# A change to a kernel

A Trainium2 kernel in raw Bass. Each change is traced through the code before it is run; then its result is given, and at the end why.

## The inputs

From the reference program:

~~~python
kernel_name = 'mk_gnn_resnorm_d1_gnn_r32_52b116'
_drawn_inputs = setup_inputs
def setup_inputs(seed: int=0):
    np.random.seed(seed)
    _w = jnp.asarray
    def _rec_inputs():
        import jax
        import jax.numpy as jnp
        _gk = jax.random.key(seed)
        x = -0.000202 + 1 * jax.random.normal(jax.random.fold_in(_gk, 1), (50000, 128), jnp.float32)
        src = jax.random.randint(jax.random.fold_in(_gk, 2), (50000,), 0, 50000, jnp.int32)
        dst = jax.random.randint(jax.random.fold_in(_gk, 3), (50000,), 0, 50000, jnp.int32)
        _o = jnp.argsort(dst, stable=True)
        src = src[_o]
        dst = dst[_o]
        edge_attr_16 = 0.000254156 + 0.999948 * jax.random.normal(jax.random.fold_in(_gk, 11), (50000, 16), jnp.float32)
        return (x, src, dst, edge_attr_16)
    x, src, dst, edge_attr_16 = _rec_inputs()
    def _L0_gnn_setup():
        import jax, jax.numpy as jnp
        import numpy as np
        N = 50000
        E = 25000
        D = 128
        DE = 16
        key = jax.random.key(seed)
        ks = jax.random.split(key, 12)
        def lin(k, fan_in, fan_out):
            bound = 1.0 / np.sqrt(fan_in)
            kw, kb = jax.random.split(k)
            W = jax.random.uniform(kw, (fan_in, fan_out), jnp.float32, -bound, bound)
            b = jax.random.uniform(kb, (fan_out,), jnp.float32, -bound, bound)
            return (W, b)
        x = jax.random.normal(ks[0], (N, D), jnp.float32)
        edge_index = jax.random.randint(ks[1], (2, E), 0, N, jnp.int64)
        edge_attr = jax.random.normal(ks[2], (E, DE), jnp.float32)
        eW1, eb1 = lin(ks[3], 2 * D + DE, D)
        eW2, eb2 = lin(ks[4], D, D)
        nW1, nb1 = lin(ks[5], 2 * D, D)
        nW2, nb2 = lin(ks[6], D, D)
        return {'x': x, 'edge_index': edge_index, 'edge_attr': edge_attr, 'eW1': eW1, 'eb1': eb1, 'eW2': eW2, 'eb2': eb2, 'nW1': nW1, 'nb1': nb1, 'nW2': nW2, 'nb2': nb2}
    _L0_gnn_all = _L0_gnn_setup()
    _L0_gnn_in = {k: v for k, v in _L0_gnn_all.items() if k in ('eW1', 'eb1', 'eW2', 'eb2', 'nW1', 'nb1', 'nW2', 'nb2')}
    del _L0_gnn_all
    return {'x': x, 'src': src, 'dst': dst, 'edge_attr_16': edge_attr_16, 'L0_gnn_eW1': _L0_gnn_in['eW1'], 'L0_gnn_eb1': _L0_gnn_in['eb1'], 'L0_gnn_eW2': _L0_gnn_in['eW2'], 'L0_gnn_eb2': _L0_gnn_in['eb2'], 'L0_gnn_nW1': _L0_gnn_in['nW1'], 'L0_gnn_nb1': _L0_gnn_in['nb1'], 'L0_gnn_nW2': _L0_gnn_in['nW2'], 'L0_gnn_nb2': _L0_gnn_in['nb2']}
def setup_inputs(seed=0):
    import zlib
    import numpy as np
    out = dict(_drawn_inputs(seed))
    spreads = {}
    factors = {'edge_attr_16': 8.0,
     'L0_gnn_eW1': 8.0,
     'L0_gnn_eb1': 23.045,
     'L0_gnn_eW2': 7.953,
     'L0_gnn_eb2': 54.405,
     'L0_gnn_nb1': 8.0,
     'L0_gnn_nb2': 3.605}
    for name, (base, spread) in spreads.items():
        noise = np.random.default_rng([zlib.crc32(name.encode()), seed]).standard_normal(out[name].shape)
        drawn = base * np.exp(spread * noise) if base else spread * noise
        out[name] = jnp.asarray(drawn.astype(out[name].dtype))
    for name, factor in factors.items():
        out[name] = (out[name] * factor).astype(out[name].dtype)
    return out
~~~

## The kernel

This version passes the check below. Parts that the changes do not touch are left out, as marked.

~~~python
from contextlib import ExitStack
import concourse.bass as bass
from concourse import mybir
P = 128
D = 128
TILES = 4
GROUP = TILES * P
WINDOW = 2 * P
EPS = 1e-5
BUCKET = 80
SLOTS = P
BUCKETS_IN_BLOCK = 8
NODE_ROWS = BUCKET * BUCKETS_IN_BLOCK // P
BLOCK = P * NODE_ROWS
BLOCK_ROWS = SLOTS * BUCKETS_IN_BLOCK
HALF = BLOCK // 2
ROW = D + 4
FINE = 5
BANK = 512
CHUNK = 14
F32 = mybir.dt.float32
F16 = mybir.dt.float16
I32 = mybir.dt.int32
ALU = mybir.AluOpType
ACT = mybir.ActivationFunctionType
AX = mybir.AxisListType
X_SRC = 26
WINDOWS = 3
ROWS_IN = 3
ATTR = 3
Q = 8
LEAD = X_SRC + 2
SLOTS_IN = 3
X_IN = 3
Y = 4
HOLD = 11
HOLD_FROM, HOLD_EVERY = 20, 6
FILL = 8
ADDED_TILES = 31
def padded_edges(E):
    return (E + GROUP - 1) // GROUP * GROUP
def gnn_kernel(nc, E, x, xxT, src_all, src_idx, dst_idx, dst_g, attrT, w1s, w1d, w1a, eb1, w2, eb2, nw1a, nb1, nw1b, nw2, nb2,
               out):
    N = x.shape[0]
    DE = attrT.shape[0]
    GROUPS = dst_g.shape[0]
    COLS = GROUPS * TILES
    BUCKETS = N // BUCKET
    BLOCKS = N // BLOCK
    LAST_P = N - BLOCKS * BLOCK
    NODE_BLOCKS = BLOCKS + 1
    PADS = GROUPS * GROUP - E
    EDGE_TILES = (E + P - 1) // P
    TABLE_BLOCKS = (BLOCK * NODE_BLOCKS // BUCKET + PADS + BUCKETS_IN_BLOCK - 1) // BUCKETS_IN_BLOCK
    COARSES = BUCKETS // FINE
    BANK_COLS = COLS // 4
    ALL = COLS + GROUP
    SPLIT = BANK
    assert BUCKETS * BUCKET == N and LAST_P == BUCKET and COARSES * FINE == BUCKETS and COARSES <= P
    assert HOLD + X_IN <= BLOCKS and HOLD_FROM + HOLD * HOLD_EVERY <= GROUPS
    assert BANK_COLS * 4 == COLS and BANK_COLS * FINE <= BANK and COLS % CHUNK == 0 and GROUPS <= P
    table = nc.dram_tensor("table", (TABLE_BLOCKS * BLOCK_ROWS, ROW), F32, kind="Internal").ap()
    edges_dram = nc.dram_tensor("edges_dram", (GROUPS, 3 * GROUP), F16, kind="Internal").ap()
    own_dram = nc.dram_tensor("own_dram", (1, 3 * GROUP), F16, kind="Internal").ap()
    first_dram = nc.dram_tensor("first_dram", (GROUPS, TILES), I32, kind="Internal").ap()
    rows_dram = nc.dram_tensor("rows_dram", (P, COLS), I32, kind="Internal").ap()
    q_dram = nc.dram_tensor("q_dram", (P, D), F32, kind="Internal").ap()
    with ExitStack() as ctx:
        def sb(name, shape, dt=F32):
            return ctx.enter_context(nc.sbuf_tensor(name, shape, dt))
        def sem(name):
            return ctx.enter_context(nc.semaphore(name))
        psum = [ctx.enter_context(nc.psum_tensor(f"psum{i}", [P, 2 * SPLIT], F32)) for i in range(4)]
        bank = [psum[i // 2][:, i % 2 * BANK:(i % 2 + 1) * BANK] for i in range(8)]
        p_src, p_dst, p_h, p_m = bank[0], bank[1], bank[2], bank[3]
        p_q = bank[4:6]
        p_look = [bank[6 + s][:, 0:TILES * FINE] for s in range(2)]
        p_count, p_fit = bank[0:4], bank[6][0:1, 0:P]
        w_src, w_dst, w_e2, w_self, w_agg, w_out = (
            sb(n, [P, D]) for n in ("w_src", "w_dst", "w_e2", "w_self", "w_agg", "w_out"))
        w_attr = sb("w_attr", [DE, D])
        b_e1, b_e2, b_n1 = sb("b_e1", [P, 1]), sb("b_e2", [P, 1]), sb("b_n1", [P, 1])
# ... lines 83 to 87 left out
        local_ids = sb("local_ids", [P, BUCKET])
        first_row = sb("first_row", [1, COLS], I32)
        idx_src, idx_dst = sb("idx_src", [P, COLS], I32), sb("idx_dst", [P, COLS], I32)
# ... lines 91 to 93 left out
        is_fine = sb("is_fine", [P, COLS, FINE], F16)
        before_tile = sb("before_tile", [P, FINE, COLS + 1], F16)
        ring = sb("ring", [P, X_SRC * TILES * D])
        x_src = [ring[:, s * TILES * D:(s + 1) * TILES * D] for s in range(X_SRC)]
# ... lines 98 to 103 left out
        is_coarseT = [sb(f"is_coarseT{s}", [P, GROUP], F16) for s in range(2)]
        same = sb("same", [P, TILES, P], F16)
        hit, look = sb("hit", [P, TILES, FINE]), sb("look", [P, TILES])
        xsT = [sb(f"xsT{s}", [P, GROUP]) for s in range(2)]
        xdT = [sb(f"xdT{s}", [P, GROUP]) for s in range(2)]
        hT = [sb(f"hT{s}", [P, GROUP]) for s in range(2)]
# ... lines 110 to 114 left out
        with ExitStack() as plan:
            def tmp(name, shape, dt=F32):
                return plan.enter_context(nc.sbuf_tensor(name, shape, dt))
# ... lines 118 to 131 left out
            reach, fullest = tmp("reach", [GROUPS, TILES]), tmp("fullest", [P, 1])
            worst, worst_all, fits = tmp("worst", [P, 1]), tmp("worst_all", [1, 1]), tmp("fits", [1, 1])
            edges_b, own_b = tmp("edges_b", [GROUPS, 3, GROUP], F16), tmp("own_b", [1, 3, GROUP], F16)
        hold = [sb(f"hold{s}", [P, 2 * BLOCK]) for s in range(HOLD)]
        def carve(tile, at, count, size):
            return [tile[:, at + s * size:at + (s + 1) * size] for s in range(count)], at + count * size
        slots_in, at = carve(ring, 0, SLOTS_IN, BUCKETS_IN_BLOCK * ROW)
        xx_in, at = carve(ring, at, X_IN, 2 * BLOCK)
        owner, at = carve(ring, at, 3, BLOCK)
        base, at = carve(ring, at, 3, BLOCK)
        uT, at = carve(ring, at, 2, BLOCK)
        slots_in = [a.rearrange("p (b c) -> p b c", c=ROW) for a in slots_in]
        owner = [a.rearrange("p (b n) -> p b n", n=BUCKET) for a in owner]
        y, _ = carve(qs, 0, Y, BLOCK)
        y_out, at = carve(windows, 0, 3, BLOCK)
        stats, at = carve(windows, at, Y, NODE_ROWS * 6)
        moments, at = carve(windows, at, Y, NODE_ROWS * 2)
        var_eps, at = carve(windows, at, Y, NODE_ROWS)
        rstd, at = carve(windows, at, Y, NODE_ROWS)
        shift, at = carve(windows, at, Y, NODE_ROWS)
# ... lines 152 to 162 left out
        s_rows_out, s_row1, s_q_out, s_window_clear = (
            sem(n) for n in ("s_rows_out", "s_row1", "s_q_out", "s_window_clear"))
        s_added = [sem(f"s_added{s}") for s in range((COLS + ADDED_TILES - 1) // ADDED_TILES)]
        s_gathered = [sem(f"s_gathered{s}") for s in range(X_SRC)]
        s_window = [sem(f"s_window{s}") for s in range(WINDOWS)]
        s_dst_gathered = [sem(f"s_dst_gathered{s}") for s in range(WINDOWS)]
        s_edges = [sem(f"s_edges{s}") for s in range(ROWS_IN)]
# ... lines 170 to 175 left out
        s_is_coarseT, s_in_tile, s_in_tile_row, s_look_mm, s_hit, s_look, s_pos = (
            sem(n) for n in ("s_is_coarseT", "s_in_tile", "s_in_tile_row", "s_look_mm", "s_hit", "s_look", "s_pos"))
        s_slots_in = [sem(f"s_slots_in{s}") for s in range(SLOTS_IN)]
        s_xx_in = [sem(f"s_xx_in{s}") for s in range(X_IN)]
        s_hold = sem("s_hold")
        s_out = [sem(f"s_out{s}") for s in range(3)]
        s_owner, s_u_mm, s_uT, s_upd_mm, s_half_n2, s_base, s_y = (
            sem(n) for n in ("s_owner", "s_u_mm", "s_uT", "s_upd_mm", "s_half_n2", "s_base", "s_y"))
        s_stats, s_moments, s_var_eps, s_rstd, s_shift, s_y_out = (
            sem(n) for n in ("s_stats", "s_moments", "s_var_eps", "s_rstd", "s_shift", "s_y_out"))
        WEIGHT_LOADS = 11
        FILL_BLOCKS = [(b, min(FILL, NODE_BLOCKS - b)) for b in range(0, NODE_BLOCKS, FILL)]
        def wait(eng, s, value):
            if value > 0:
                eng.wait_ge(s, value)
        def loads_in(slot_count, b):
            return 16 * (b // slot_count + 1)
        def tiles_of(g):
            return max(0, min(TILES, EDGE_TILES - g * TILES))
        def tiles_before(g, slots):
            return sum(tiles_of(h) for h in range(g % slots, g, slots))
        def x_and_xT(b):
            p, r, _ = node_shape(b)
            both = hold[b] if b < HOLD else xx_in[(b - HOLD) % X_IN]
            return both[0:p, 0:r * D], both[:, BLOCK:BLOCK + p * r]
        def wait_xx(eng, b):
            if b < HOLD:
                eng.wait_ge(s_hold, 16 * HOLD)
            else:
                eng.wait_ge(s_xx_in[(b - HOLD) % X_IN], loads_in(X_IN, b - HOLD))
        def node_shape(b):
            return (P, NODE_ROWS, BUCKETS_IN_BLOCK) if b < BLOCKS else (LAST_P, 1, 1)
        def rows_of(ap, b):
            p, r, _ = node_shape(b)
            return ap[b * BLOCK:b * BLOCK + p * r, :].rearrange("(p r) d -> p (r d)", p=p)
        def slot_rows(b, n):
            return table[b * BLOCK_ROWS:(b + n) * BLOCK_ROWS, :].rearrange("(k p b) c -> p k (b c)", p=P, b=BUCKETS_IN_BLOCK)
        def by_row(ap, b):
            p, r, _ = node_shape(b)
            if b < BLOCKS:
                return ap[:, :].rearrange("f (r a p) -> f a p r", r=r, a=2)
            return ap[:, 0:p]
        def u_halves(b):
            if b < BLOCKS:
                return [psum[b % 2][:, a * SPLIT:a * SPLIT + HALF] for a in range(2)]
            return [psum[b % 2][:, 0:LAST_P]]
        def u_psum(b):
            if b < BLOCKS:
                return psum[b % 2][:, :].rearrange("f (a n) -> f a n", a=2)[:, :, 0:HALF].rearrange(
                    "f a (p r) -> f a p r", r=NODE_ROWS)
            return psum[b % 2][:, 0:LAST_P]
        block = ctx.enter_context(nc.Block())
        @block.sync
        def _(sp):
            sp.dma_start(idx_src[:], src_idx).then_inc(s_idx_src, 16)
# ... lines 231 to 239 left out
            def load_attr(g):
                if g >= GROUPS:
                    return
                wait(sp, s_h_mm, g - ATTR + 1)
                sp.dma_start(attr[g % ATTR][:], attrT[:, g * GROUP:(g + 1) * GROUP]).then_inc(s_attr[g % ATTR], 16)
            def load_edges(rows, g):
                if g >= GROUPS:
                    return
                wait(sp, s_in_tile_row, g - ROWS_IN + 1)
                sp.dma_start(edges[g % ROWS_IN][:], rows.partition_broadcast(P)).then_inc(s_edges[g % ROWS_IN], 16)
# ... lines 250 to 261 left out
            def load_windows(g):
                if g >= GROUPS:
                    return
                wait(sp, s_dst_turned, g - WINDOWS + 1)
                for t in range(TILES):
                    at = sp.value_load(first_row[0:1, g * TILES + t:g * TILES + t + 1], min_val=0, max_val=N - WINDOW)
                    sp.dma_start(window[g % WINDOWS][:, t, :], x[bass.ds(at, WINDOW), :].rearrange("(p r) d -> p (r d)", p=P)
                                 ).then_inc(s_window[g % WINDOWS], 16)
            def pass_on_gathered(g):
                if g >= GROUPS:
                    return
                wait(sp, s_dst_gathered[g % WINDOWS], (g // WINDOWS + 1) * (16 * TILES))
                sp.sem_inc(s_window[g % WINDOWS], 16 * TILES)
            def load_hold(g):
                b, odd = divmod(g - HOLD_FROM, HOLD_EVERY)
                if odd or not 0 <= b < HOLD:
                    return
                if b == 0:
                    sp.wait_ge(s_fill, 16 * len(FILL_BLOCKS))
                    sp.wait_ge(s_ident, 1)
                    sp.wait_ge(s_iota, 2)
                    sp.wait_ge(s_pos, 1)
                sp.dma_start(hold[b][:], xxT[b]).then_inc(s_hold, 16)
            with sp.If_eq(sp.to_reg(fit), 1):
                for g in range(-3, GROUPS):
                    load_edges(edges_dram[min(g + 3, GROUPS - 1)], g + 3)
                    load_windows(g + 3)
                    if g >= 0:
                        load_attr(g + 3)
                    load_hold(g)
            with sp.Else():
                for g in range(-3, GROUPS):
                    load_edges(own_dram[0], g + 3)
                    pass_on_gathered(g + 3)
                    if g >= 0:
                        load_attr(g + 3)
                    load_hold(g)
            sp.wait_ge(s_src_turned, GROUPS)
            def load_xx(b):
                if b >= NODE_BLOCKS:
                    return
                wait(sp, s_base, b - X_IN + 1 if b >= HOLD + X_IN else 0)
                wait(sp, s_u_mm, b - X_IN + 1 if b >= HOLD + X_IN else 0)
                sp.dma_start(xx_in[(b - HOLD) % X_IN], xxT[b]).then_inc(s_xx_in[(b - HOLD) % X_IN], 16)
            def load_slots(b):
                wait(sp, s_u_mm, b - SLOTS_IN + 1)
                sp.dma_start(slots_in[b % SLOTS_IN].rearrange("p b c -> p (b c)"), slot_rows(b, 1)[:, 0, :]
                             ).then_inc(s_slots_in[b % SLOTS_IN], 16)
            for b in range(HOLD, HOLD + X_IN):
                load_xx(b)
            for s in range(Q):
                sp.wait_ge(s_scattered[s], 16 * sum(tiles_of(g) for g in range(s, GROUPS, Q)))
            for b in range(NODE_BLOCKS):
                if b >= HOLD + X_IN:
                    load_xx(b)
                load_slots(b)
            for s in range(3):
                sp.wait_ge(s_out[s], 16 * ((NODE_BLOCKS - s + 2) // 3))
        @block.gpsimd
        def _(pool):
# ... lines 322 to 326 left out
            def gather(rows, idx, g, t, done):
                pool.indirect_dma_start(
                    rows, None, x[:, :], bass.IndirectOffsetOnAxis(ap=idx[:, g * TILES + t:g * TILES + t + 1], axis=0)
                ).then_inc(done, 16)
            def gather_src(g):
                if g >= GROUPS:
                    return
                wait(pool, s_src_turned, g - X_SRC + 1)
                for t in range(tiles_of(g)):
                    gather(x_src[g % X_SRC][:, t * D:(t + 1) * D], idx_src, g, t, s_gathered[g % X_SRC])
            def gather_dst(g):
                if g >= GROUPS:
                    return
                wait(pool, s_dst_turned, g - WINDOWS + 1)
                for t in range(TILES):
                    gather(window[g % WINDOWS][:, t, 0:D], idx_dst, g, t, s_dst_gathered[g % WINDOWS])
# ... lines 343 to 400 left out
            pool.wait_ge(s_src_turned, GROUPS)
            def node(b):
                p, r, _ = node_shape(b)
                wait_xx(pool, b)
                wait(pool, s_y, b - 2)
                bias = half_n2[0:p, :].unsqueeze(1).to_broadcast([p, r, D])
                v = lambda a: a[0:p, 0:r * D].rearrange("p (r d) -> p r d", r=r)
                pool.tensor_tensor(v(base[b % 3]), v(x_and_xT(b)[0]), bias, ALU.add).then_inc(s_base, 1)
            def node_rstd(b):
                p, r, _ = node_shape(b)
                wait(pool, s_var_eps, b + 1)
                wait(pool, s_y_out, b - Y + 1)
                pool.tensor_tensor(rstd[b % Y][0:p, 0:r], var_eps[b % Y][0:p, 0:r], minus_half[0:p, 0:r],
                                   ALU.pow).then_inc(s_rstd, 1)
# ... lines 415 to 421 left out
        def _(pe):
# ... lines 423 to 435 left out
            def turn_src(g):
                if g >= GROUPS:
                    return
                wait(pe, s_gathered[g % X_SRC], 16 * (tiles_before(g, X_SRC) + tiles_of(g)))
                wait(pe, s_xsT, g)
                for t in range(TILES):
                    last = nc.tensor.transpose(p_src[:, t * P:(t + 1) * P], x_src[g % X_SRC][:, t * D:(t + 1) * D], ident[:])
                last.then_inc(s_src_turned, 1)
# ... lines 444 to 454 left out
            def look_up(g):
                if g >= GROUPS:
                    return
                wait(pe, s_is_coarseT, g + 1)
                wait(pe, s_pos, g - 1)
                for t in range(TILES):
                    last = nc.tensor.matmul(p_look[g % 2][:, t * FINE:(t + 1) * FINE], is_coarseT[g % 2][0:COARSES, t * P:(t + 1) * P],
                                            before_tile[0:COARSES, :, g * TILES + t], start=True, stop=True)
                last.then_inc(s_look_mm, 1)
            def q_mm(g):
                wait(pe, s_mT, g + 1)
                wait(pe, s_q, 2 * (g - 1))
                for t in range(TILES):
                    last = nc.tensor.matmul(p_q[g % 2][:, t * D:(t + 1) * D], mT[g % 2][:, t * P:(t + 1) * P], w_agg[:],
                                            start=True, stop=True)
                last.then_inc(s_q_mm, 1)
# ... lines 471 to 474 left out
            for g in range(GROUPS):
# ... lines 476 to 480 left out
                wait(pe, s_xdT, g + 1)
                nc.tensor.matmul(p_h, w_dst[:], xdT[g % 2][:], start=False, stop=True).then_inc(s_h_mm, 1)
                turn_dst(g + 1)
                turn_src(g + 1)
                if g > 0:
                    q_mm(g - 1)
                look_up(g + 1)
                wait(pe, s_hT, g + 1)
                wait(pe, s_mT, g)
                nc.tensor.matmul(p_m, w_e2[:], hT[g % 2][:], start=True, stop=True).then_inc(s_m_mm, 1)
            q_mm(GROUPS - 1)
            pe.wait_ge(s_q, 2 * GROUPS)
            def u_mm(b):
                p, r, buckets = node_shape(b)
                wait_xx(pe, b)
                wait(pe, s_owner, b + 1)
                wait(pe, s_uT, b - 1)
                u = u_halves(b)
                n = p * r // len(u)
                for a in range(len(u)):
                    nc.tensor.matmul(u[a], w_self[:], x_and_xT(b)[1][:, a * n:(a + 1) * n], start=True, stop=True)
                for k in range(buckets):
                    o = k * BUCKET % n
                    last = nc.tensor.matmul(u[k * BUCKET // n][:, o:o + BUCKET], slots_in[b % SLOTS_IN][:, k, 0:D],
                                            owner[b % 3][:, k, :], start=False, stop=True, skip_group_check=True)
                last.then_inc(s_u_mm, 1)
            def upd_mm(b):
                p, r, _ = node_shape(b)
                wait(pe, s_uT, b + 1)
                wait(pe, s_y, b - 1)
                for j in range(r):
                    last = nc.tensor.matmul(psum[2 + b % 2][0:p, j * D:(j + 1) * D],
                                            uT[b % 2][:, j * p:(j + 1) * p], w_out[:], start=True, stop=True)
                last.then_inc(s_upd_mm, 1)
# ... lines 515 to 520 left out
        def _(act):
# ... lines 522 to 526 left out
            def copy_xd(g):
                if g >= GROUPS:
                    return
                wait(act, s_dst_turned, g + 1)
                wait(act, s_h_mm, g - 1)
                nc.scalar.copy(xdT[g % 2][:], p_dst).then_inc(s_xdT, 1)
            copy_xd(0)
            for g in range(GROUPS):
                wait(act, s_h_mm, g + 1)
                wait(act, s_m_mm, g - 1)
                nc.scalar.activation(hT[g % 2][:], p_h, ACT.Silu, bias=b_e1[:, 0:1]).then_inc(s_hT, 1)
                copy_xd(g + 1)
                wait(act, s_m_mm, g + 1)
                wait(act, s_q_mm, g - 1)
                nc.scalar.activation(mT[g % 2][:], p_m, ACT.Silu, bias=b_e2[:, 0:1]).then_inc(s_mT, 1)
            def silu_u(b):
                wait(act, s_u_mm, b + 1)
                wait(act, s_upd_mm, b - 1)
                nc.scalar.activation(by_row(uT[b % 2], b), u_psum(b), ACT.Silu, bias=b_n1[:, 0:1]).then_inc(s_uT, 1)
            def scale_out(b):
                p, r, _ = node_shape(b)
                wait(act, s_shift, b + 1)
                wait(act, s_out[b % 3], 16 * (b // 3))
                for j in range(r):
                    last = nc.scalar.activation(y_out[b % 3][0:p, j * D:(j + 1) * D], y[b % Y][0:p, j * D:(j + 1) * D],
                                                ACT.Identity, bias=shift[b % Y][0:p, j:j + 1], scale=rstd[b % Y][0:p, j:j + 1])
                last.then_inc(s_y_out, 1)
                act.wait_ge(s_y_out, b + 1)
                act.dma_start(rows_of(out, b), y_out[b % 3][0:p, 0:r * D]).then_inc(s_out[b % 3], 16)
            for b in range(NODE_BLOCKS + 3):
                if b < NODE_BLOCKS:
                    silu_u(b)
                if b >= 3:
                    scale_out(b - 3)
        @block.vector
        def _(dve):
            V = nc.vector
# ... lines 564 to 580 left out
            def quotient(out):
                V.tensor_tensor(out, whole[:], low[:], ALU.subtract).then_inc(s_plan, 1)
# ... lines 583 to 619 left out
            V.tensor_tensor(reach[:], dst_max[:], dst_first[:], ALU.subtract).then_inc(s_plan, 1)
            V.tensor_copy(row_f[:], row_i[:])
            V.tensor_copy(part_f[:], slot_i[:, 0:1])
            V.tensor_copy(local_ids[:], bucket_i[:, 0:BUCKET])
            dve.wait_ge(s_plan, 18)
            V.tensor_reduce(worst[0:GROUPS, :], reach[:], AX.X, ALU.max).then_inc(s_plan, 1)
            V.memset(sums[:, :, 0:1], 0.0)
# ... lines 627 to 691 left out
            def find_pos(g):
                if g >= GROUPS:
                    return
                cols = slice(g * TILES, (g + 1) * TILES)
                wait(dve, s_look_mm, g + 1)
                V.tensor_tensor(hit[:], p_look[g % 2].rearrange("p (t f) -> p t f", f=FINE), is_fine[:, cols, :], ALU.mult
                                ).then_inc(s_hit, 1)
                dve.wait_ge(s_hit, g + 1)
                V.tensor_reduce(look[:], hit[:], AX.X, ALU.add).then_inc(s_look, 1)
# ... lines 701 to 720 left out
            def find_owner(b):
                p, r, buckets = node_shape(b)
                wait(dve, s_slots_in[b % SLOTS_IN], loads_in(SLOTS_IN, b))
                wait(dve, s_u_mm, b - 2)
                ids = slots_in[b % SLOTS_IN][:, 0:buckets, D:D + 1]
                V.tensor_tensor(owner[b % 3][:, 0:buckets, :], local_ids[:].unsqueeze(1).to_broadcast([P, buckets, BUCKET]),
                                ids.to_broadcast([P, buckets, BUCKET]), ALU.is_equal).then_inc(s_owner, 1)
# ... lines 728 to 745 left out
            def shift_of(b):
                p, r, _ = node_shape(b)
                dve.wait_ge(s_rstd, b + 1)
                V.scalar_tensor_tensor(out=shift[b % Y][0:p, 0:r], in0=moments[b % Y][0:p, 0:r, 0], scalar=-1.0,
                                       in1=rstd[b % Y][0:p, 0:r], op0=ALU.mult, op1=ALU.mult).then_inc(s_shift, 1)
            for b in range(2):
                find_owner(b)
            for b in range(NODE_BLOCKS):
                if b + 2 < NODE_BLOCKS:
                    find_owner(b + 2)
                moments_of(b)
                if b > 0:
                    shift_of(b - 1)
            shift_of(NODE_BLOCKS - 1)
def kernel(**inputs):
    import numpy as np
    import concourse.bacc as bacc
    from concourse.bass_utils import run_bass_kernel_spmd
    a = {k: np.asarray(v) for k, v in inputs.items()}
    x, src, dst, attr = a["x"], a["src"], a["dst"], a["edge_attr_16"]
    N, E = x.shape[0], src.shape[0]
    pads = padded_edges(E) - E
    def by_partition(idx):
        return idx.reshape(-1, P).T
    def by_group(idx):
        rows = idx.reshape(-1, GROUP)
        return np.concatenate([rows, np.zeros((P - len(rows), GROUP), idx.dtype)])
    def by_block(x):
        blocks, last = N // BLOCK, N % BLOCK
        both = np.zeros((blocks + 1, P, 2 * BLOCK), x.dtype)
        both[:blocks, :, :BLOCK] = x[:blocks * BLOCK].reshape(blocks, P, BLOCK)
        both[:blocks, :, BLOCK:] = x[:blocks * BLOCK].reshape(blocks, BLOCK, D).transpose(0, 2, 1)
        both[blocks, :last, :D] = x[blocks * BLOCK:]
        both[blocks, :, BLOCK:BLOCK + last] = x[blocks * BLOCK:].T
        return both
    no_node = ((-(-N // BLOCK) * BLOCK) + BUCKET * np.arange(pads)).astype(src.dtype)
    dst_padded = np.concatenate([dst, np.full(pads, N - 1, dst.dtype)])
    src_padded = np.concatenate([src, no_node])
    eW1, nW1 = a["L0_gnn_eW1"], a["L0_gnn_nW1"]
    arrays = {
        "x_d": x, "xxT_d": by_block(x),
        "src_all_d": np.concatenate([by_partition(src_padded), by_group(src_padded)], axis=1),
        "src_idx_d": by_partition(np.concatenate([src, np.zeros(pads, src.dtype)])),
        "dst_idx_d": by_partition(dst_padded), "dst_g_d": dst_padded.reshape(-1, GROUP),
# ... lines 790 to 797 left out
    args = [nc.dram_tensor(k, v.shape, mybir.dt.from_np(v.dtype), kind="ExternalInput").ap() for k, v in arrays.items()]
    out = nc.dram_tensor("out", (N, D), F32, kind="ExternalOutput").ap()
# ... lines 800 to 803 left out
~~~

## The check

Each version is built for the chip and then run in the instruction-level simulator with its race detector on. The run must end, and the outputs must be finite and agree with the reference within bounds. A version can fail by a data race, a semaphore race, a deadlock, NaN or inf, wrong values, a read of memory that it has not written, or a refusal by the build. The simulator fills memory that was never written with NaN and refuses most reads of bytes that still belong to an earlier tile.

## Change 1, to the kernel above

~~~diff
--- before.py
+++ after.py
@@ -30,16 +30,18 @@
 ATTR = 3
 Q = 8
 LEAD = X_SRC + 2
-SLOTS_IN = 3
-X_IN = 3
+SLOTS_IN = 4
+X_IN = 11
+HOLD = 8
+SELF_FROM = 14
+SELF = 2
 Y = 4
-HOLD = 11
-HOLD_FROM, HOLD_EVERY = 20, 6
+ACT_ROWS = 4
 FILL = 8
 ADDED_TILES = 31
 def padded_edges(E):
     return (E + GROUP - 1) // GROUP * GROUP
-def gnn_kernel(nc, E, x, xxT, src_all, src_idx, dst_idx, dst_g, attrT, w1s, w1d, w1a, eb1, w2, eb2, nw1a, nb1, nw1b, nw2, nb2,
+def gnn_kernel(nc, E, x, xT, src_all, src_idx, dst_idx, dst_g, attrT, w1s, w1d, w1a, eb1, w2, eb2, nw1a, nb1, nw1b, nw2, nb2,
                out):
     N = x.shape[0]
     DE = attrT.shape[0]
@@ -57,13 +59,14 @@
     ALL = COLS + GROUP
     SPLIT = BANK
     assert BUCKETS * BUCKET == N and LAST_P == BUCKET and COARSES * FINE == BUCKETS and COARSES <= P
-    assert HOLD + X_IN <= BLOCKS and HOLD_FROM + HOLD * HOLD_EVERY <= GROUPS
+    assert HOLD < X_IN <= BLOCKS and SELF_FROM + NODE_BLOCKS <= GROUPS and SELF_FROM > X_SRC - LEAD + 4
     assert BANK_COLS * 4 == COLS and BANK_COLS * FINE <= BANK and COLS % CHUNK == 0 and GROUPS <= P
     table = nc.dram_tensor("table", (TABLE_BLOCKS * BLOCK_ROWS, ROW), F32, kind="Internal").ap()
     edges_dram = nc.dram_tensor("edges_dram", (GROUPS, 3 * GROUP), F16, kind="Internal").ap()
     own_dram = nc.dram_tensor("own_dram", (1, 3 * GROUP), F16, kind="Internal").ap()
     first_dram = nc.dram_tensor("first_dram", (GROUPS, TILES), I32, kind="Internal").ap()
     rows_dram = nc.dram_tensor("rows_dram", (P, COLS), I32, kind="Internal").ap()
+    u0_dram = nc.dram_tensor("u0_dram", (NODE_BLOCKS, P, BLOCK), F32, kind="Internal").ap()
     q_dram = nc.dram_tensor("q_dram", (P, D), F32, kind="Internal").ap()
     with ExitStack() as ctx:
         def sb(name, shape, dt=F32):
@@ -74,7 +77,7 @@
         bank = [psum[i // 2][:, i % 2 * BANK:(i % 2 + 1) * BANK] for i in range(8)]
         p_src, p_dst, p_h, p_m = bank[0], bank[1], bank[2], bank[3]
         p_q = bank[4:6]
-        p_look = [bank[6 + s][:, 0:TILES * FINE] for s in range(2)]
+        p_look, p_self = bank[6][:, 0:TILES * FINE], bank[7][:, 0:HALF]
         p_count, p_fit = bank[0:4], bank[6][0:1, 0:P]
         w_src, w_dst, w_e2, w_self, w_agg, w_out = (
             sb(n, [P, D]) for n in ("w_src", "w_dst", "w_e2", "w_self", "w_agg", "w_out"))
@@ -132,11 +135,16 @@
             reach, fullest = tmp("reach", [GROUPS, TILES]), tmp("fullest", [P, 1])
             worst, worst_all, fits = tmp("worst", [P, 1]), tmp("worst_all", [1, 1]), tmp("fits", [1, 1])
             edges_b, own_b = tmp("edges_b", [GROUPS, 3, GROUP], F16), tmp("own_b", [1, 3, GROUP], F16)
-        hold = [sb(f"hold{s}", [P, 2 * BLOCK]) for s in range(HOLD)]
+        hold_x = [sb(f"hold_x{s}", [P, BLOCK])[:, :] for s in range(HOLD)]
+        hold_u0 = [sb(f"hold_u0{s}", [P, BLOCK])[:, :] for s in range(HOLD)]
+        xT_in = [sb(f"xT_in{s}", [P, BLOCK]) for s in range(SELF)]
+        u0_out = [sb(f"u0_out{s}", [P, BLOCK]) for s in range(SELF)]
         def carve(tile, at, count, size):
             return [tile[:, at + s * size:at + (s + 1) * size] for s in range(count)], at + count * size
         slots_in, at = carve(ring, 0, SLOTS_IN, BUCKETS_IN_BLOCK * ROW)
-        xx_in, at = carve(ring, at, X_IN, 2 * BLOCK)
+        ring_x, at = carve(ring, at, X_IN - HOLD, BLOCK)
+        ring_u0, at = carve(ring, at, X_IN - HOLD, BLOCK)
+        x_in, u0_in = hold_x + ring_x, hold_u0 + ring_u0
         owner, at = carve(ring, at, 3, BLOCK)
         base, at = carve(ring, at, 3, BLOCK)
         uT, at = carve(ring, at, 2, BLOCK)
@@ -163,7 +171,7 @@
         s_rows_out, s_row1, s_q_out, s_window_clear = (
             sem(n) for n in ("s_rows_out", "s_row1", "s_q_out", "s_window_clear"))
         s_added = [sem(f"s_added{s}") for s in range((COLS + ADDED_TILES - 1) // ADDED_TILES)]
-        s_gathered = [sem(f"s_gathered{s}") for s in range(X_SRC)]
+        s_gathered = [sem(f"s_gathered{s}") for s in range(X_SRC // 2)]
         s_window = [sem(f"s_window{s}") for s in range(WINDOWS)]
         s_dst_gathered = [sem(f"s_dst_gathered{s}") for s in range(WINDOWS)]
         s_edges = [sem(f"s_edges{s}") for s in range(ROWS_IN)]
@@ -176,8 +184,11 @@
         s_is_coarseT, s_in_tile, s_in_tile_row, s_look_mm, s_hit, s_look, s_pos = (
             sem(n) for n in ("s_is_coarseT", "s_in_tile", "s_in_tile_row", "s_look_mm", "s_hit", "s_look", "s_pos"))
         s_slots_in = [sem(f"s_slots_in{s}") for s in range(SLOTS_IN)]
-        s_xx_in = [sem(f"s_xx_in{s}") for s in range(X_IN)]
-        s_hold = sem("s_hold")
+        s_xu_in = [sem(f"s_xu_in{s}") for s in range(X_IN)]
+        s_xT_in = [sem(f"s_xT_in{s}") for s in range(SELF)]
+        s_u0_out = [sem(f"s_u0_out{s}") for s in range(SELF)]
+        s_self_mm, s_u0, s_bits, s_seed, s_y_out_dve = (
+            sem(n) for n in ("s_self_mm", "s_u0", "s_bits", "s_seed", "s_y_out_dve"))
         s_out = [sem(f"s_out{s}") for s in range(3)]
         s_owner, s_u_mm, s_uT, s_upd_mm, s_half_n2, s_base, s_y = (
             sem(n) for n in ("s_owner", "s_u_mm", "s_uT", "s_upd_mm", "s_half_n2", "s_base", "s_y"))
@@ -192,17 +203,20 @@
             return 16 * (b // slot_count + 1)
         def tiles_of(g):
             return max(0, min(TILES, EDGE_TILES - g * TILES))
+        def pair(g):
+            return g // 2 % (X_SRC // 2)
+        def pair_gathered(g):
+            return 16 * sum(tiles_of(h) for h in range(g // 2 * 2 + 2) if pair(h) == pair(g))
         def tiles_before(g, slots):
             return sum(tiles_of(h) for h in range(g % slots, g, slots))
-        def x_and_xT(b):
-            p, r, _ = node_shape(b)
-            both = hold[b] if b < HOLD else xx_in[(b - HOLD) % X_IN]
-            return both[0:p, 0:r * D], both[:, BLOCK:BLOCK + p * r]
-        def wait_xx(eng, b):
-            if b < HOLD:
-                eng.wait_ge(s_hold, 16 * HOLD)
-            else:
-                eng.wait_ge(s_xx_in[(b - HOLD) % X_IN], loads_in(X_IN, b - HOLD))
+        def halves(b):
+            return [slice(a * HALF, (a + 1) * HALF) for a in range(2)] if b < BLOCKS else [slice(0, LAST_P)]
+        def xu_loaded(b):
+            return sum(16 if c < HOLD else 32 for c in range(b % X_IN, b + 1, X_IN))
+        def u0_stored(b):
+            return 16 * sum(1 for c in range(HOLD, b + 1) if c % SELF == b % SELF)
+        def u0_of(b):
+            return hold_u0[b] if b < HOLD else u0_out[b % SELF]
         def node_shape(b):
             return (P, NODE_ROWS, BUCKETS_IN_BLOCK) if b < BLOCKS else (LAST_P, 1, 1)
         def rows_of(ap, b):
@@ -210,10 +224,10 @@
             return ap[b * BLOCK:b * BLOCK + p * r, :].rearrange("(p r) d -> p (r d)", p=p)
         def slot_rows(b, n):
             return table[b * BLOCK_ROWS:(b + n) * BLOCK_ROWS, :].rearrange("(k p b) c -> p k (b c)", p=P, b=BUCKETS_IN_BLOCK)
-        def by_row(ap, b):
+        def by_half(ap, b):
             p, r, _ = node_shape(b)
             if b < BLOCKS:
-                return ap[:, :].rearrange("f (r a p) -> f a p r", r=r, a=2)
+                return ap[:, :].rearrange("f (r a p) -> f a r p", r=r, a=2)
             return ap[:, 0:p]
         def u_halves(b):
             if b < BLOCKS:
@@ -222,8 +236,22 @@
         def u_psum(b):
             if b < BLOCKS:
                 return psum[b % 2][:, :].rearrange("f (a n) -> f a n", a=2)[:, :, 0:HALF].rearrange(
-                    "f a (p r) -> f a p r", r=NODE_ROWS)
+                    "f a (r p) -> f a r p", r=NODE_ROWS)
             return psum[b % 2][:, 0:LAST_P]
+        def u_seed(b):
+            if b < BLOCKS:
+                return psum[b % 2][:, :].rearrange("f (a n) -> f a n", a=2)[:, :, 0:HALF]
+            return psum[b % 2][:, 0:LAST_P]
+        def u0_halves(b):
+            if b < BLOCKS:
+                return u0_in[b % X_IN].rearrange("f (a n) -> f a n", a=2)
+            return u0_in[b % X_IN][:, 0:LAST_P]
+        def u_bucket(b, k):
+            if b < BLOCKS:
+                half, at = divmod(k * BUCKET // NODE_ROWS, P // 2)
+                rows = u_halves(b)[half].rearrange("f (r p) -> f r p", r=NODE_ROWS)
+                return rows[:, :, at:at + BUCKET // NODE_ROWS]
+            return u_halves(b)[0].rearrange("f (p r) -> f r p", r=NODE_ROWS)
         block = ctx.enter_context(nc.Block())
         @block.sync
         def _(sp):
@@ -272,49 +300,69 @@
                     return
                 wait(sp, s_dst_gathered[g % WINDOWS], (g // WINDOWS + 1) * (16 * TILES))
                 sp.sem_inc(s_window[g % WINDOWS], 16 * TILES)
-            def load_hold(g):
-                b, odd = divmod(g - HOLD_FROM, HOLD_EVERY)
-                if odd or not 0 <= b < HOLD:
-                    return
+            def serve_self(g):
+                b = g - SELF_FROM + 2
                 if b == 0:
                     sp.wait_ge(s_fill, 16 * len(FILL_BLOCKS))
                     sp.wait_ge(s_ident, 1)
                     sp.wait_ge(s_iota, 2)
                     sp.wait_ge(s_pos, 1)
-                sp.dma_start(hold[b][:], xxT[b]).then_inc(s_hold, 16)
+                if 0 <= b < NODE_BLOCKS:
+                    wait(sp, s_self_mm, 2 * (b - SELF + 1))
+                    n = halves(b)[-1].stop
+                    sp.dma_start(xT_in[b % SELF][:, 0:n], xT[b][:, 0:n]).then_inc(s_xT_in[b % SELF], 16)
+                if 0 <= b < HOLD:
+                    sp.dma_start(x_in[b], rows_of(x, b)).then_inc(s_xu_in[b], 16)
+                if HOLD <= b - 4 < NODE_BLOCKS:
+                    store_u0(b - 4)
+            def store_u0(b):
+                n = halves(b)[-1].stop
+                sp.wait_ge(s_u0, 2 * b + len(halves(b)))
+                sp.dma_start(u0_dram[b][:, 0:n], u0_out[b % SELF][:, 0:n]).then_inc(s_u0_out[b % SELF], 16)
             with sp.If_eq(sp.to_reg(fit), 1):
                 for g in range(-3, GROUPS):
                     load_edges(edges_dram[min(g + 3, GROUPS - 1)], g + 3)
                     load_windows(g + 3)
                     if g >= 0:
                         load_attr(g + 3)
-                    load_hold(g)
+                    serve_self(g)
             with sp.Else():
                 for g in range(-3, GROUPS):
                     load_edges(own_dram[0], g + 3)
                     pass_on_gathered(g + 3)
                     if g >= 0:
                         load_attr(g + 3)
-                    load_hold(g)
+                    serve_self(g)
+            for b in range(max(HOLD, GROUPS - SELF_FROM - 2), NODE_BLOCKS):
+                store_u0(b)
             sp.wait_ge(s_src_turned, GROUPS)
-            def load_xx(b):
-                if b >= NODE_BLOCKS:
-                    return
-                wait(sp, s_base, b - X_IN + 1 if b >= HOLD + X_IN else 0)
-                wait(sp, s_u_mm, b - X_IN + 1 if b >= HOLD + X_IN else 0)
-                sp.dma_start(xx_in[(b - HOLD) % X_IN], xxT[b]).then_inc(s_xx_in[(b - HOLD) % X_IN], 16)
+            def load_x(b):
+                if not HOLD <= b < NODE_BLOCKS:
+                    return
+                p, r, _ = node_shape(b)
+                wait(sp, s_base, b - X_IN + 1)
+                sp.dma_start(x_in[b % X_IN][0:p, 0:r * D], rows_of(x, b)).then_inc(s_xu_in[b % X_IN], 16)
+            def load_u0(b):
+                if not HOLD <= b < NODE_BLOCKS:
+                    return
+                n = halves(b)[-1].stop
+                wait(sp, s_seed, b - X_IN + 1)
+                sp.wait_ge(s_u0_out[b % SELF], u0_stored(b))
+                sp.dma_start(u0_in[b % X_IN][:, 0:n], u0_dram[b][:, 0:n]).then_inc(s_xu_in[b % X_IN], 16)
             def load_slots(b):
                 wait(sp, s_u_mm, b - SLOTS_IN + 1)
                 sp.dma_start(slots_in[b % SLOTS_IN].rearrange("p b c -> p (b c)"), slot_rows(b, 1)[:, 0, :]
                              ).then_inc(s_slots_in[b % SLOTS_IN], 16)
-            for b in range(HOLD, HOLD + X_IN):
-                load_xx(b)
+            for b in range(HOLD, X_IN):
+                load_x(b)
+                load_u0(b)
             for s in range(Q):
                 sp.wait_ge(s_scattered[s], 16 * sum(tiles_of(g) for g in range(s, GROUPS, Q)))
             for b in range(NODE_BLOCKS):
-                if b >= HOLD + X_IN:
-                    load_xx(b)
                 load_slots(b)
+                if b >= SLOTS_IN:
+                    load_x(b + X_IN - SLOTS_IN)
+                    load_u0(b + X_IN - SLOTS_IN)
             for s in range(3):
                 sp.wait_ge(s_out[s], 16 * ((NODE_BLOCKS - s + 2) // 3))
         @block.gpsimd
@@ -333,7 +381,7 @@
                     return
                 wait(pool, s_src_turned, g - X_SRC + 1)
                 for t in range(tiles_of(g)):
-                    gather(x_src[g % X_SRC][:, t * D:(t + 1) * D], idx_src, g, t, s_gathered[g % X_SRC])
+                    gather(x_src[g % X_SRC][:, t * D:(t + 1) * D], idx_src, g, t, s_gathered[pair(g)])
             def gather_dst(g):
                 if g >= GROUPS:
                     return
@@ -401,11 +449,11 @@
             pool.wait_ge(s_src_turned, GROUPS)
             def node(b):
                 p, r, _ = node_shape(b)
-                wait_xx(pool, b)
+                wait(pool, s_xu_in[b % X_IN], xu_loaded(b))
                 wait(pool, s_y, b - 2)
                 bias = half_n2[0:p, :].unsqueeze(1).to_broadcast([p, r, D])
                 v = lambda a: a[0:p, 0:r * D].rearrange("p (r d) -> p r d", r=r)
-                pool.tensor_tensor(v(base[b % 3]), v(x_and_xT(b)[0]), bias, ALU.add).then_inc(s_base, 1)
+                pool.tensor_tensor(v(base[b % 3]), v(x_in[b % X_IN]), bias, ALU.add).then_inc(s_base, 1)
             def node_rstd(b):
                 p, r, _ = node_shape(b)
                 wait(pool, s_var_eps, b + 1)
@@ -436,7 +484,7 @@
             def turn_src(g):
                 if g >= GROUPS:
                     return
-                wait(pe, s_gathered[g % X_SRC], 16 * (tiles_before(g, X_SRC) + tiles_of(g)))
+                wait(pe, s_gathered[pair(g)], pair_gathered(g))
                 wait(pe, s_xsT, g)
                 for t in range(TILES):
                     last = nc.tensor.transpose(p_src[:, t * P:(t + 1) * P], x_src[g % X_SRC][:, t * D:(t + 1) * D], ident[:])
@@ -456,11 +504,20 @@
                 if g >= GROUPS:
                     return
                 wait(pe, s_is_coarseT, g + 1)
-                wait(pe, s_pos, g - 1)
+                wait(pe, s_pos, g)
                 for t in range(TILES):
-                    last = nc.tensor.matmul(p_look[g % 2][:, t * FINE:(t + 1) * FINE], is_coarseT[g % 2][0:COARSES, t * P:(t + 1) * P],
+                    last = nc.tensor.matmul(p_look[:, t * FINE:(t + 1) * FINE], is_coarseT[g % 2][0:COARSES, t * P:(t + 1) * P],
                                             before_tile[0:COARSES, :, g * TILES + t], start=True, stop=True)
                 last.then_inc(s_look_mm, 1)
+            def self_mm(g, a):
+                b = g - SELF_FROM
+                if not 0 <= b < NODE_BLOCKS or a >= len(halves(b)):
+                    return
+                wait(pe, s_xT_in[b % SELF], loads_in(SELF, b))
+                wait(pe, s_u0, 2 * b + a)
+                cols = halves(b)[a]
+                nc.tensor.matmul(p_self[:, 0:cols.stop - cols.start], w_self[:], xT_in[b % SELF][:, cols], start=True, stop=True
+                                 ).then_inc(s_self_mm, 1)
             def q_mm(g):
                 wait(pe, s_mT, g + 1)
                 wait(pe, s_q, 2 * (g - 1))
@@ -481,28 +538,30 @@
                 wait(pe, s_xdT, g + 1)
                 nc.tensor.matmul(p_h, w_dst[:], xdT[g % 2][:], start=False, stop=True).then_inc(s_h_mm, 1)
                 turn_dst(g + 1)
+                self_mm(g, 0)
                 turn_src(g + 1)
                 if g > 0:
                     q_mm(g - 1)
                 look_up(g + 1)
+                self_mm(g, 1)
                 wait(pe, s_hT, g + 1)
                 wait(pe, s_mT, g)
                 nc.tensor.matmul(p_m, w_e2[:], hT[g % 2][:], start=True, stop=True).then_inc(s_m_mm, 1)
             q_mm(GROUPS - 1)
             pe.wait_ge(s_q, 2 * GROUPS)
+            for i in range(2):
+                for a in range(2):
+                    last = nc.tensor.matmul(psum[i][:, a * SPLIT:a * SPLIT + HALF], w_self[:], hT[0][:, 0:HALF],
+                                            start=True, stop=True)
+            last.then_inc(s_bits, 1)
             def u_mm(b):
-                p, r, buckets = node_shape(b)
-                wait_xx(pe, b)
+                _, _, buckets = node_shape(b)
+                wait(pe, s_seed, b + 1)
                 wait(pe, s_owner, b + 1)
-                wait(pe, s_uT, b - 1)
-                u = u_halves(b)
-                n = p * r // len(u)
-                for a in range(len(u)):
-                    nc.tensor.matmul(u[a], w_self[:], x_and_xT(b)[1][:, a * n:(a + 1) * n], start=True, stop=True)
                 for k in range(buckets):
-                    o = k * BUCKET % n
-                    last = nc.tensor.matmul(u[k * BUCKET // n][:, o:o + BUCKET], slots_in[b % SLOTS_IN][:, k, 0:D],
-                                            owner[b % 3][:, k, :], start=False, stop=True, skip_group_check=True)
+                    last = nc.tensor.matmul(u_bucket(b, k), slots_in[b % SLOTS_IN][:, k, 0:D],
+                                            owner[b % 3][:, k, :].rearrange("s (r p) -> s r p", r=NODE_ROWS),
+                                            start=False, stop=True, skip_group_check=True)
                 last.then_inc(s_u_mm, 1)
             def upd_mm(b):
                 p, r, _ = node_shape(b)
@@ -530,32 +589,57 @@
                 wait(act, s_dst_turned, g + 1)
                 wait(act, s_h_mm, g - 1)
                 nc.scalar.copy(xdT[g % 2][:], p_dst).then_inc(s_xdT, 1)
+            def copy_u0(g, a):
+                b = g - SELF_FROM
+                if not 0 <= b < NODE_BLOCKS or a >= len(halves(b)):
+                    return
+                wait(act, s_self_mm, 2 * b + a + 1)
+                if b >= HOLD + SELF:
+                    wait(act, s_u0_out[b % SELF], u0_stored(b - SELF))
+                cols = halves(b)[a]
+                nc.scalar.copy(u0_of(b)[:, cols], p_self[:, 0:cols.stop - cols.start]).then_inc(s_u0, 1)
             copy_xd(0)
             for g in range(GROUPS):
                 wait(act, s_h_mm, g + 1)
                 wait(act, s_m_mm, g - 1)
                 nc.scalar.activation(hT[g % 2][:], p_h, ACT.Silu, bias=b_e1[:, 0:1]).then_inc(s_hT, 1)
                 copy_xd(g + 1)
+                copy_u0(g, 0)
+                copy_u0(g, 1)
                 wait(act, s_m_mm, g + 1)
                 wait(act, s_q_mm, g - 1)
                 nc.scalar.activation(mT[g % 2][:], p_m, ACT.Silu, bias=b_e2[:, 0:1]).then_inc(s_mT, 1)
+            def seed_u(b):
+                if b >= NODE_BLOCKS:
+                    return
+                if b < HOLD:
+                    act.wait_ge(s_u0, 2 * (b + 1))
+                else:
+                    act.wait_ge(s_xu_in[b % X_IN], xu_loaded(b))
+                wait(act, s_uT, b - 1)
+                nc.scalar.copy(u_seed(b), u0_halves(b)).then_inc(s_seed, 1)
             def silu_u(b):
                 wait(act, s_u_mm, b + 1)
                 wait(act, s_upd_mm, b - 1)
-                nc.scalar.activation(by_row(uT[b % 2], b), u_psum(b), ACT.Silu, bias=b_n1[:, 0:1]).then_inc(s_uT, 1)
+                nc.scalar.activation(by_half(uT[b % 2], b), u_psum(b), ACT.Silu, bias=b_n1[:, 0:1]).then_inc(s_uT, 1)
             def scale_out(b):
                 p, r, _ = node_shape(b)
                 wait(act, s_shift, b + 1)
                 wait(act, s_out[b % 3], 16 * (b // 3))
-                for j in range(r):
+                for j in range(min(r, ACT_ROWS)):
                     last = nc.scalar.activation(y_out[b % 3][0:p, j * D:(j + 1) * D], y[b % Y][0:p, j * D:(j + 1) * D],
                                                 ACT.Identity, bias=shift[b % Y][0:p, j:j + 1], scale=rstd[b % Y][0:p, j:j + 1])
                 last.then_inc(s_y_out, 1)
                 act.wait_ge(s_y_out, b + 1)
+                wait(act, s_y_out_dve, min(b + 1, BLOCKS))
                 act.dma_start(rows_of(out, b), y_out[b % 3][0:p, 0:r * D]).then_inc(s_out[b % 3], 16)
+            act.wait_ge(s_bits, 1)
+            for b in range(2):
+                seed_u(b)
             for b in range(NODE_BLOCKS + 3):
                 if b < NODE_BLOCKS:
                     silu_u(b)
+                    seed_u(b + 2)
                 if b >= 3:
                     scale_out(b - 3)
         @block.vector
@@ -620,7 +704,8 @@
             V.tensor_tensor(reach[:], dst_max[:], dst_first[:], ALU.subtract).then_inc(s_plan, 1)
             V.tensor_copy(row_f[:], row_i[:])
             V.tensor_copy(part_f[:], slot_i[:, 0:1])
-            V.tensor_copy(local_ids[:], bucket_i[:, 0:BUCKET])
+            V.tensor_copy(local_ids[:].rearrange("p (r n) -> p r n", r=NODE_ROWS),
+                          bucket_i[:, 0:BUCKET].rearrange("p (n r) -> p r n", r=NODE_ROWS))
             dve.wait_ge(s_plan, 18)
             V.tensor_reduce(worst[0:GROUPS, :], reach[:], AX.X, ALU.max).then_inc(s_plan, 1)
             V.memset(sums[:, :, 0:1], 0.0)
@@ -694,7 +779,7 @@
                     return
                 cols = slice(g * TILES, (g + 1) * TILES)
                 wait(dve, s_look_mm, g + 1)
-                V.tensor_tensor(hit[:], p_look[g % 2].rearrange("p (t f) -> p t f", f=FINE), is_fine[:, cols, :], ALU.mult
+                V.tensor_tensor(hit[:], p_look.rearrange("p (t f) -> p t f", f=FINE), is_fine[:, cols, :], ALU.mult
                                 ).then_inc(s_hit, 1)
                 dve.wait_ge(s_hit, g + 1)
                 V.tensor_reduce(look[:], hit[:], AX.X, ALU.add).then_inc(s_look, 1)
@@ -748,6 +833,16 @@
                 dve.wait_ge(s_rstd, b + 1)
                 V.scalar_tensor_tensor(out=shift[b % Y][0:p, 0:r], in0=moments[b % Y][0:p, 0:r, 0], scalar=-1.0,
                                        in1=rstd[b % Y][0:p, 0:r], op0=ALU.mult, op1=ALU.mult).then_inc(s_shift, 1)
+            def scale_rest(b):
+                p, r, _ = node_shape(b)
+                if r <= ACT_ROWS:
+                    return
+                wait(dve, s_shift, b + 1)
+                wait(dve, s_out[b % 3], 16 * (b // 3))
+                for j in range(ACT_ROWS, r):
+                    last = V.tensor_scalar(y_out[b % 3][0:p, j * D:(j + 1) * D], y[b % Y][0:p, j * D:(j + 1) * D],
+                                           rstd[b % Y][0:p, j:j + 1], shift[b % Y][0:p, j:j + 1], ALU.mult, ALU.add)
+                last.then_inc(s_y_out_dve, 1)
             for b in range(2):
                 find_owner(b)
             for b in range(NODE_BLOCKS):
@@ -756,7 +851,11 @@
                 moments_of(b)
                 if b > 0:
                     shift_of(b - 1)
+                if b > 1:
+                    scale_rest(b - 2)
             shift_of(NODE_BLOCKS - 1)
+            for b in range(NODE_BLOCKS - 2, NODE_BLOCKS):
+                scale_rest(b)
 def kernel(**inputs):
     import numpy as np
     import concourse.bacc as bacc
@@ -772,18 +871,17 @@
         return np.concatenate([rows, np.zeros((P - len(rows), GROUP), idx.dtype)])
     def by_block(x):
         blocks, last = N // BLOCK, N % BLOCK
-        both = np.zeros((blocks + 1, P, 2 * BLOCK), x.dtype)
-        both[:blocks, :, :BLOCK] = x[:blocks * BLOCK].reshape(blocks, P, BLOCK)
-        both[:blocks, :, BLOCK:] = x[:blocks * BLOCK].reshape(blocks, BLOCK, D).transpose(0, 2, 1)
-        both[blocks, :last, :D] = x[blocks * BLOCK:]
-        both[blocks, :, BLOCK:BLOCK + last] = x[blocks * BLOCK:].T
-        return both
+        rows = np.zeros((blocks + 1, D, BLOCK), x.dtype)
+        halves = x[:blocks * BLOCK].reshape(blocks, 2, P // 2, NODE_ROWS, D)
+        rows[:blocks] = halves.transpose(0, 4, 1, 3, 2).reshape(blocks, D, BLOCK)
+        rows[blocks, :, :last] = x[blocks * BLOCK:].T
+        return rows
     no_node = ((-(-N // BLOCK) * BLOCK) + BUCKET * np.arange(pads)).astype(src.dtype)
     dst_padded = np.concatenate([dst, np.full(pads, N - 1, dst.dtype)])
     src_padded = np.concatenate([src, no_node])
     eW1, nW1 = a["L0_gnn_eW1"], a["L0_gnn_nW1"]
     arrays = {
-        "x_d": x, "xxT_d": by_block(x),
+        "x_d": x, "xT_d": by_block(x),
         "src_all_d": np.concatenate([by_partition(src_padded), by_group(src_padded)], axis=1),
         "src_idx_d": by_partition(np.concatenate([src, np.zeros(pads, src.dtype)])),
         "dst_idx_d": by_partition(dst_padded), "dst_g_d": dst_padded.reshape(-1, GROUP),
~~~

### Trace

**Step 1. The diff, hunk by hunk.**
- Constants: `SLOTS_IN` 4, `X_IN` 11, `HOLD` 8, `SELF_FROM` 14, `SELF` 2, `ACT_ROWS` 4. The assert changes, and `u0_dram` is new.
- PSUM: `p_look` becomes one area in bank 6, and `p_self` takes bank 7.
- SBUF: `hold` becomes `hold_x`, `hold_u0`, `xT_in` and `u0_out`. The ring is carved anew.
- Semaphores: `s_gathered` is shared by pairs of groups. `s_xu_in`, `s_xT_in`, `s_u0_out`, `s_self_mm`, `s_u0`, `s_bits`, `s_seed` and `s_y_out_dve` are new.
- Helpers: column order in a half becomes (r p), through `by_half`, `u_psum`, `u_seed`, `u0_halves` and `u_bucket`.
- Sync: `serve_self` and `store_u0` in the group loop; later `load_x` and `load_u0`.
- Pool: `node` reads `x_in`; gathers count on `s_gathered[pair(g)]`.
- PE: `look_up` waits for `s_pos` at g; `self_mm`, the bits matmuls and a new `u_mm`.
- ACT: `copy_u0`, `seed_u`, four rows in `scale_out`.
- DVE: permuted `local_ids`, `scale_rest`.
- Host: `by_block` gives permuted x transposes.

**Step 2. Sizes.** N = 50000 gives NODE_ROWS 5, BLOCK 640, HALF 320, BLOCKS 78, LAST_P 80, NODE_BLOCKS 79, GROUPS 98, COLS 392. The assert holds: 8 < 11 <= 78, 14 + 79 = 93 <= 98, 14 > 2. Ring columns are 26·512 = 13312; the carve takes 4·1056 + 3·640 + 3·640 + 3·640 + 3·640 + 2·640 = 13184. It fits. Outside the ring, 11·5120 = 56320 bytes become 16·2560 + 4·2560 = 51200, so SBUF shrinks. Semaphores fall by 13 + 4 and rise by 21, net four; the left-out declarations hide the total.

**Step 3. Is the permutation consistent?** `by_block` sends node a·320 + p·5 + r to column a·320 + r·64 + p. `u_bucket` for k = 5 computes divmod(80, 64) = (1, 16), so half 1, rows 16 to 31, five values of r. `local_ids` at r·16 + n holds n·5 + r, which matches. `by_half` writes r·128 + a·64 + p, the row layout that `upd_mm` reads. In the last block "(p r)" puts the result at column p·5 + r, the node's own number. Layout is right.

**Step 4. Could the shared `s_gathered` let a wait through early?** Groups 0 and 1 share semaphore 0, and both turns wait for 128. Group 26 adds to it only after `s_src_turned` reaches 1, by which time 128 was already met. No early passage arises there.

**Step 5. Does the single `p_look` hold?** `look_up(g)` waits for `s_pos` at g, meaning `find_pos(g-1)` has read bank 6. The old wait was one lower for two areas. Where DVE calls `find_pos` in its loop is left out, so whether that tighter wait always clears cannot be shown here.

**Step 6. `p_self` between PE and ACT.** `self_mm(g, a)` waits `s_u0` at 2b + a, and `copy_u0` waits `s_self_mm` at 2b + a + 1. For b = 0: matmul (0), copy makes `s_u0` 1, matmul (1), copy makes it 2. ACT reaches `copy_u0(g, 0)` after hT(g) and `copy_xd(g+1)`; PE has issued h_mm(g) and `turn_dst(g+1)` before. The handshake alone runs and orders bank 7.

**Step 7. The xT double buffer on the sync queue.** In `serve_self(g)`, b = g - 12, and the load does `wait(sp, s_self_mm, 2 * (b - SELF + 1))`, that is 2(b - 1). Block b reuses the slot of b - 2, so both halves of b - 2 must be done.
- g = 12, b = 0 and g = 13, b = 1: no wait is emitted for `s_self_mm`.
- g = 14, b = 2: waits for 2, block 0, whose matmuls PE runs in its own iteration 14. Block 0 was loaded at g = 12, so it proceeds.
- In general sync iteration g waits for PE's `self_mm(g, 1)` of block g - 14. That is tight, but so far only backward in data.

**Step 8. Does the store of u0 come early enough?** Sync runs `store_u0(b - 4)` at the end of the same `serve_self`, after the load and its wait. ACT, for `b >= HOLD + SELF`, does `wait(act, s_u0_out[b % SELF], u0_stored(b - SELF))`. The first such block is 10, in ACT iteration g = 24; `u0_stored(8)` counts only c = 8, so the value is 16 on `s_u0_out[0]`.

The first store is block 8, when b - 4 = 8, so b = 12 and g = 24. At that iteration the queue first does `wait(sp, s_self_mm, 22)`.

Values then: blocks 0 to 9 give `s_self_mm` 20 and `s_u0` 20. PE iteration 24 runs `self_mm(24, 0)`: `s_xT_in[0]` needs 16·6 = 96, reached by loads 0, 2, 4, 6, 8 and 10 (the last at g = 22), and `s_u0` 20 is there. `s_self_mm` becomes 21. `self_mm(24, 1)` waits for `s_u0` at 2·10 + 1 = 21. Only `copy_u0(24, 0)` can make it 21, and that waits for `s_u0_out[0]` at 16.

**Step 9. Is there any other way out?** `s_u0_out` is incremented only in `store_u0`, and `s_self_mm` only in `self_mm`, once per half. The first sync DMA to `u0_dram` is behind the wait for 22. The later loop `for b in range(max(HOLD, GROUPS - SELF_FROM - 2), NODE_BLOCKS)` begins at 82 and is empty. Both arms of the `If_eq` call `serve_self`, so the data's choice does not matter. Each engine executes its waits in program order. The cycle is closed: sync waits for PE half 1 of block 10; PE waits for ACT's copy of half 0; ACT waits for sync's store of block 8, placed after sync's wait.

**Step 10. What could be met before g = 24?** The reuse of planning memory by `hold_x`, `xT_in` and `hold_u0` rests on the `b == 0` waits, starting at g = 12 rather than 20. They still ask for `s_fill`, `s_ident`, `s_iota` and `s_pos`; the last readers of the temporaries are partly left out. No printed line shows an unordered access.

**Step 11. The later phase, briefly.** The `s_bits` matmuls set the written bits of 320 columns in each of four banks, so the copied seed is then added to by `start=False`; the Trainium skill's PSUM page says engine writes leave those bits alone. `scale_rest` and `scale_out` fill disjoint rows of `y_out`, and the output DMA waits on both. None of this is reached.

**Step 12. Weighing.** The cycle at group 24 holds on every schedule and needs no unseen line. Possible trouble in unseen ordering of planning memory or the tighter `s_pos` wait ranks below it, and the latter would also end as a hang. The forecast is a deadlock among sync, PE and ACT at block 10.

Verdict before the run: it deadlocks (chance of passing: 3 in 100).

### Result

The version deadlocked.

~~~text
DeadlockException: Deadlock detected!
simulate(): machine quiescent with 10 timeline(s) still parked — deadlock:
  Core 0: PE waits for ACT, ACT waits for SP, SP waits for PE.
  The program has branches, so an instruction said to be still to come may never run.
  Core 0: PE is stuck at I-29623 (Matmult, kernel.py:519): s_u0 (Sem215) is 20 and must be >= 21. ACT I-34472 (TensorCopy, kernel.py:600) would add 1, but ACT is stuck at it; 136 more instructions would add to it.
  Core 0: ACT is stuck at I-34472 (TensorCopy, kernel.py:600): s_u0_out0 (Sem212) is 0 and must be >= 16. SP I-1823 (DMACopy, kernel.py:321) would add 16, but comes 1 instruction after I-1821, where SP is stuck; 71 more instructions would add to it.
  Core 0: SP is stuck at I-1821 (DMACopy, kernel.py:313): s_self_mm (Sem214) is 21 and must be >= 22. PE I-29623 (Matmult, kernel.py:519) would add 1, but PE is stuck at it; 135 more instructions would add to it.
  Core 0: DVE is stuck at I-37935 (EventSemaphore, just before kernel.py:756): s_src_turned (Sem177) is 26 and must be >= 27. PE I-29653 (Matmult, kernel.py:490) would add 1, but comes 22 instructions after I-29623, where PE is stuck; 71 more instructions would add to it.
  Core 0: PL is stuck at I-8784 (EventSemaphore, just before kernel.py:407): s_q (Sem187) is 48 and must be >= 50. DVE I-37938 (TensorCopy, kernel.py:792) would add 1, but comes 2 instructions after I-37935, where DVE is stuck; 147 more instructions would add to it.
~~~

## Trying a fix

Steps 8 and 9 found it: SP's `s_self_mm` 21 of 22, PE's `s_u0` 20 of 21 and ACT's `s_u0_out0` 0 of 16 are that cycle. `store_u0(b - 4)` must precede the load's wait in `serve_self`; DVE and PL merely queue behind PE.

~~~diff
--- before.py
+++ after.py
@@ -308,4 +308,6 @@
                     sp.wait_ge(s_iota, 2)
                     sp.wait_ge(s_pos, 1)
+                if HOLD <= b - 4 < NODE_BLOCKS:
+                    store_u0(b - 4)
                 if 0 <= b < NODE_BLOCKS:
                     wait(sp, s_self_mm, 2 * (b - SELF + 1))
@@ -314,6 +316,4 @@
                 if 0 <= b < HOLD:
                     sp.dma_start(x_in[b], rows_of(x, b)).then_inc(s_xu_in[b], 16)
-                if HOLD <= b - 4 < NODE_BLOCKS:
-                    store_u0(b - 4)
             def store_u0(b):
                 n = halves(b)[-1].stop
~~~

At group g the store needs only the copies of block g - 16, made by ACT two groups earlier. It then releases ACT's copy of block g - 14, PE's second half follows, and the load's wait clears. Counts and space are unchanged. The remaining risk is the node phase, which the failing run never reached: the seeded PSUM sums, the ring reuse and `scale_rest`. Its printed waits look consistent, so a pass is more likely than not. Chance of passing: 85 in 100.

The patched version passed the check.

The pass confirms the order: the store of block g - 16 goes ahead of the load, and the node phase then ran clean; no chip ran it. The patch cures the fault and gives up nothing: the load's wait already implies more `s_u0` counts than the store asks for. The later `store_u0` loop stays empty, and its start, 82, still matches the unchanged store groups. The "must" of the try is too strict: by the printed waits, `store_u0(b - 3)` at the old place would also store block g - 16 in time, at group g - 1, but that was not run.

## Why change 1 failed

The deciding rule comes from the code: each queue meets its waits in program order, and a semaphore whose only increments stand behind the cycle does not rise. Before the change, `load_hold` waited for no product of PE on its blocks and nothing was stored back in sync's group loop. A chip would hang as well: the Trainium skill's page on hangs lists an unsatisfiable set of waits.

The trace in hindsight. The forecast before the run was right, by the right cause. Steps 8 and 9 decided it and hold, as does step 7's relation to PE's iteration g. Step 5 (place of `find_pos`), step 10 (last readers of the planning memory) and part of step 2 (semaphore total) rested on left-out lines. The patched version keeps the `s_pos` wait, the shared `s_gathered`, the permuted layout, the seeding and the first loads at g = 12, so its pass settles those doubts for the check, though not for a chip.

To carry over. When a load and a store-back share one in-order queue in a software pipeline, write out for each reuse of the output buffer which store frees it, and check that no wait ahead of that store on the queue needs work that waits, directly or through another engine, for the freed buffer.
